# A change to a kernel

A Trainium2 kernel in raw Bass. Each change is traced through the code before it is run; then its result is given, and at the end why.

## The inputs

From the reference program:

~~~python
kernel_name = 'mk_gps_d1_gnn_r8_93bc4c'
~~~

The reference program's inputs, by name, type and shape:

~~~text
x: float32 [6250, 256]
src: int32 [106250]
dst: int32 [106250]
edge_weight: float32 [106250]
edge_weight_n2: float32 [106250]
L0_gnn_weight_low: float32 [256, 256]
L0_gnn_weight_high: float32 [256, 256]
L0_gnn_weight_mlp: float32 [256, 256]
L0_gnn_att_vec_low: float32 [256, 1]
L0_gnn_att_vec_high: float32 [256, 1]
L0_gnn_att_vec_mlp: float32 [256, 1]
L0_gnn_att_vec: float32 [3, 3]
L0_mix_w_qkv: float32 [256, 768]
L0_mix_b_qkv: float32 [768]
L0_mix_kln_g: float32 [32]
L0_mix_kln_b: float32 [32]
L0_mix_vln_g: float32 [32]
L0_mix_vln_b: float32 [32]
L0_mix_w1: float32 [256, 256]
L0_mix_b1: float32 [256]
L0_mix_w2: float32 [256, 256]
L0_mix_b2: float32 [256]
L0_ffn_attention_mask: float32 [8, 1, 1, 512]
L0_ffn_wr: float32 [256, 1]
L0_ffn_br: float32 [1]
L0_ffn_w1: float32 [256, 1024]
L0_ffn_b1: float32 [1024]
L0_ffn_w2: float32 [1024, 256]
L0_ffn_b2: float32 [256]
~~~

## The kernel

This version passes the check below. Parts that the changes do not touch are left out, as marked.

~~~python
from contextlib import ExitStack
import concourse.bass as bass
from concourse import mybir
F32 = mybir.dt.float32
F16 = mybir.dt.float16
I32 = mybir.dt.int32
U16 = mybir.dt.uint16
BF16 = mybir.dt.bfloat16
ALU = mybir.AluOpType
ACT = mybir.ActivationFunctionType
AX = mybir.AxisListType
P = 128
BK = 64
HALF = 8
H1, H2 = 13, 8
HG = 6
BB = 30
GS = 10
GROUPS = BB // GS
GC = 32
OFF = 2016
GR = 16
RR = 32
EPS = 1e-5
SENTINEL = -3.0e38
def ds(start, size):
    return bass.ds(start, size)
def wait(eng, sem, value):
    if isinstance(value, int) and value <= 0:
        return
    eng.wait_ge(sem, value)
def build(nc, a, out):
    N, D = a["x"].shape
    E = a["src"].shape[0]
    HID = a["L0_ffn_w1"].shape[1]
    T = -(-N // P)
    TAIL = N - (T - 1) * P
    NB = 2 * T
    KD = D // P
    KF = HID // P
    HEADS, HC = 8, 32
    G = -(-E // (P * BB))
    SLOTS = G * BB
    FULL = E // P
    REST = E - FULL * P
    PR = -(-(BB * P + NB) // GC)
    UNITS = GC // 2
    STEPS = PR * UNITS
    CAP = 2 * STEPS
    CHUNKS = G * STEPS
    NT = NB + 1
    NR = H1 * H2
    COLS = 2 * -(-(E + NB * G) // (2 * P))
    PAIRS = COLS // 2
    PBITS = (PAIRS - 1).bit_length()
    NG = -(-COLS // HALF)
    SCAT = 16 * UNITS
    KEEP = max(1, int(0.5 * N)) - 1
    EARLY = 3
    Q = T // 2
    NW = 27
    assert D == 256 and HID == 1024 and T == 49 and NB < NT <= NR and G % 2 == 0 and G == 28
    assert PR <= P and BB * P + NB - OFF <= 2048 and OFF % GC == 0 and BB % HG == 0 and FULL < SLOTS
    assert CHUNKS * 2 < 2 ** 17 and NG * HALF * P // 2 <= CHUNKS and (COLS - GR) % 2 == 0 and (NB * BK) // (BK * H2) < H1
    xn_dram = nc.dram_tensor("xn_rows", (N, D), F32).ap()
    rec_dram = nc.dram_tensor("sorted_records", (CHUNKS, 8), F32).ap()
    with ExitStack() as ctx:
        sems = {}
        def S(name):
            if name not in sems:
                sems[name] = ctx.enter_context(nc.semaphore(name))
            return sems[name]
        def sb(name, shape, dt=F32):
            return ctx.enter_context(nc.sbuf_tensor(name, shape, dt))
        AW = 24256
# ... lines 76 to 90 left out
            def __init__(self, at):
                self.at = at
            def take(self, shape, dt=F32):
                t = place_at(self.at, shape, dt)
                n = 1
                for m in shape[1:]:
                    n *= m
                self.at += n if dt in (F32, I32) else -(-n // 2)
                return t
# ... lines 100 to 104 left out
        MIXED = r1.at
# ... lines 106 to 120 left out
        SORTED = r1.at
        oh = r1.take([P, BB, NB], BF16)
        prod = r1.take([P, BB, NB + GS], F16)
        quot = r1.take([P, 2, GS, P])
        cell = r1.take([P, BB, GC], BF16)
        cellrec = r1.take([P, BB, GC * 4])
        steps = r1.take([P, STEPS], BF16)
        diag = r1.take([P, NB])
        rankf = r1.take([P, GROUPS * NB], F16)
        stage_rec = r1.take([P, 2, GC * 4])
        iota_q = r1.take([P, STEPS], U16)
        r2 = Region(first_use)
        w1m = r2.take([P, KD, D])
        w2m = r2.take([P, KD, D])
        wmlp = r2.take([P, KD, D])
        b2m = r2.take([P, D])
        b2m3 = r2.take([P, D], BF16)
        w1p = r2.take([P, KD, D])
        assert r2.at <= first_use + 11 * D
        r2 = Region(kn_at)
        fold = r2.take([P, 2, KD, P])
        wqt = r2.take([P, KD, D])
        r2 = Region(kn_at)
        ht = r2.take([P, 2, KD, P])
        ml = r2.take([P, 2, D])
        atm = place_at(sq_at, [P, KD, D])
        r2 = Region(MIXED)
        w1f = r2.take([P, KD, HID])
        w2f = r2.take([P, KF, D])
        wlow = r2.take([P, KD, D])
        whigh = r2.take([P, KD, D])
        att_rows = r2.take([P, 2, D])
        wr = r2.take([P, D])
        x1 = r2.take([P, D])
        x2n = r2.take([P, D])
        assert r2.at <= SORTED
        r2 = Region(SORTED)
        gring = r2.take([P, GR, D])
        msel = r2.take([P, 4, P])
        agg = r2.take([P, 2, D])
        aggt = r2.take([P, KD, 2, P])
        lh = r2.take([P, 2 * D])
        x2t = r2.take([P, KD, P])
        lg_prod = r2.take([P, 2, D])
        fh = r2.take([P, KF, P])
        cmpb = r2.take([P, 15, T])
        rring = r2.take([P, RR, 4])
        wkey = r2.take([P, T])
        keyi = r2.take([P, 4, T], I32)
        keyf = r2.take([P, 4, T])
        cand = r2.take([P, 15])
        cnt = r2.take([P, 15])
        thr = r2.take([P, 2, 5])
        mask = r2.take([P, T])
        lead = {"base": 0, "side": 0}
        def lead_take(where, shape, dt=F32):
            n = 1
            for m in shape[1:]:
                n *= m
            width = n if dt in (F32, I32) else -(-n // 2)
            at = lead[where]
            lead[where] = at + width
            assert lead[where] <= T * D
            flat = (base if where == "base" else side)[0:shape[0], at:at + width]
            if dt != F32:
                flat = flat.bitcast(dt)
            if len(shape) == 2:
                return flat
            names = "abc"[:len(shape) - 1]
            return flat.rearrange(f"p ({' '.join(names)}) -> p {' '.join(names)}", **dict(zip(names, shape[1:])))
        digit = lead_take("base", [P, 3, SLOTS], I32)
        h12 = lead_take("base", [P, 2, SLOTS], BF16)
        oh2 = lead_take("base", [P, SLOTS * H2], BF16)
        oh1 = lead_take("side", [P, SLOTS * H1], BF16)
        grid = lead_take("base", [P, H1, HG], I32)
        grid_eq = lead_take("base", [P, H1, HG])
        jmask = lead_take("base", [P, HG])
        hmask = lead_take("base", [P, H1])
        spread = lead_take("base", [P, H2, H1, H2])
        hsel = lead_take("base", [P, G * H2, HG])
        hcnt = lead_take("base", [P, G, H2])
        cnt_i = lead_take("base", [P, G], I32)
        cnt_b = lead_take("base", [P, G], I32)
        runs = lead_take("base", [P, G])
        runs_all = lead_take("base", [P, G])
        lposs = lead_take("base", [P, G])
        fill = lead_take("base", [P, G])
# ... lines 208 to 224 left out
        before = sb("before", [P, P], BF16)
# ... lines 226 to 279 left out
        bank = [ctx.enter_context(nc.psum_tensor(f"bank{i}", [P, 512], F32)) for i in range(8)]
        psT = [bank[2][:, 0:256], bank[2][:, 256:512]]
        RANKS = GROUPS * NB
        DEST = 320
        block = ctx.enter_context(nc.Block())
        def each_tile(eng, body, first_peeled=True):
            body(0, 0)
            body(0, 1)
            with eng.Fori(1, Q) as q:
                body(q, 0)
                body(q, 1)
            body(Q, 0)
        NORM = T // 4
        MIX = NORM + 2
        def schedule(eng, slot, normalise, middle, mix):
            def pair(it, tile, at):
                for par in range(2):
                    slot(2 * it + at + par, par, lambda t, *pieces, par=par: tile(
                        8 * it + 4 * par + t, 4 * it + 2 * par + t // 2, t % 2, *pieces))
            pair(0, normalise, 0)
            with eng.Fori(1, NORM // 2) as it:
                pair(it, normalise, 0)
            middle()
            pair(0, mix, MIX)
            with eng.Fori(1, NORM // 2) as it:
                pair(it, mix, MIX)
        def pair_ranges(eng, i):
            v = eng.value_load(packed[0:1, ds(i, 1)], min_val=0, max_val=2 ** (3 * PBITS) - 1)
            one = 2 ** PBITS
            return [eng.snap(e, min_val=0, max_val=PAIRS - 1) for e in (v % one, (v // one) % one, v // (one * one))]
        def bucket_pairs(eng, lo, hi, body):
            body(lo, 0, True)
            more = eng.snap(hi - lo, min_val=0, max_val=PAIRS - 1)
            twos = eng.snap(more // 2, min_val=0, max_val=PAIRS // 2)
            with eng.If(twos > 0):
                with eng.Fori(0, twos) as t:
                    body(lo + 2 * t + 1, 1, False)
                    body(lo + 2 * t + 2, 0, False)
            with eng.If(more % 2 > 0):
                body(hi, 1, False)
        def pipeline(eng, stage, before_end=None):
            stage(0, True, False, False, False)
            stage(1, True, True, False, False)
            stage(2, True, True, True, False)
            with eng.Fori(3, T) as i:
                stage(i, True, True, True, True)
            stage(T, False, True, True, True)
            stage(T + 1, False, False, True, True)
            if before_end is not None:
                before_end()
            stage(T + 2, False, False, False, True)
        def rows(dram, i, n=P):
            return dram[ds(i * P, n), :] if not isinstance(i, int) else dram[i * P:i * P + n, :]
        def last(q):
            return isinstance(q, int) and q == Q
        @block.sync
        def _(sp):
            sp.wait_ge(S("raw_padded"), 3)
            for k, name in ((0, "src"), (3, "dst"), (1, "edge_weight"), (2, "edge_weight_n2")):
                v = a[name]
                dst = raw[:, k, :].bitcast(I32) if k in (0, 3) else raw[:, k, :]
                sem = S("src_loaded") if k == 0 else S("raw_loaded")
                with nc.allow_non_contiguous_dma(reason="the few edges beyond whole columns"):
                    sp.dma_start(dst[:, 0:FULL], v[0:FULL * P].rearrange("(p t) -> p t", p=P)).then_inc(sem, 16)
                    sp.dma_start(dst[0:REST, FULL:FULL + 1], v[FULL * P:E].rearrange("(p t) -> p t", t=1)).then_inc(sem, 16)
            sp.dma_start(wqkv[:, :, :], a["L0_mix_w_qkv"].rearrange("(k p) n -> p k n", p=P)).then_inc(S("qkv_loaded"), 16)
            sp.dma_start(bqkv[:, :], a["L0_mix_b_qkv"].rearrange("(o n) -> o n", o=1).to_broadcast([P, 3 * D])).then_inc(S("qkv_loaded"), 16)
            def load_x(q, par):
                i = 2 * q + par
                wait(sp, S("xn_ready"), i - 1)
                n = TAIL if last(q) else P
                if last(q):
                    sp.wait_ge(S("tail_zeroed"), 1)
                sp.dma_start(xl[0:n, par, :], rows(a["x"], i, n)).then_inc(S(f"x_loaded{par}"), 16)
            def store_xn(q, par):
                i = 2 * q + par
                n = TAIL if last(q) else P
                sp.wait_ge(S("xn_ready"), i + 1)
                sp.dma_start(rows(xn_dram, i, n), xs[0:n, par, :]).then_inc(S(f"xn_stored{par}"), 16)
# ... lines 359 to 390 left out
            load_x(Q, 0)
            store_xn(Q - 1, 1)
            store_xn(Q, 0)
            sp.wait_ge(S("xn_stored0"), 16 * (Q + 1))
            sp.wait_ge(S("xn_stored1"), 16 * Q)
            def load_mix(q, par):
                i = 2 * q + par
                wait(sp, S("mix_read"), i - 1)
                n = TAIL if last(q) else P
                if isinstance(q, int) and q == 0:
                    sp.wait_ge(S("kv_summed"), 1)
                sp.dma_start(xs[0:n, par, :], rows(xn_dram, i, n)).then_inc(S(f"mix_loaded{par}"), 16)
                sp.dma_start(xl[0:n, par, :], rows(a["x"], i, n)).then_inc(S(f"mix_loaded{par}"), 16)
            each_tile(sp, load_mix)
            sp.wait_ge(S("mix_read"), T)
            sp.wait_ge(S("l3_ready"), T)
            for t, name in ((w1f, "L0_ffn_w1"), (w2f, "L0_ffn_w2"), (wlow, "L0_gnn_weight_low"), (whigh, "L0_gnn_weight_high")):
                sp.dma_start(t[:, :, :], a[name].rearrange("(k p) n -> p k n", p=P)).then_inc(S("ffn_loaded"), 16)
            sp.dma_start(x1[:, :], a["L0_ffn_b2"].rearrange("(o n) -> o n", o=1).to_broadcast([P, D])).then_inc(S("b2f_loaded"), 16)
            for k, name in enumerate(("L0_gnn_att_vec_low", "L0_gnn_att_vec_high")):
                sp.dma_start(att_rows[:, k, :], a[name].rearrange("d o -> o d").to_broadcast([P, D])).then_inc(S("rows_loaded"), 16)
            sp.dma_start(wr[:, :], a["L0_ffn_wr"].rearrange("d o -> o d").to_broadcast([P, D])).then_inc(S("rows_loaded"), 16)
            for par in range(2):
                sp.wait_ge(S(f"scattered{par}"), SCAT * (G // 2))
            def load_records(group, ring):
                src = rec_dram[ds(group * (P * HALF // 2), P * HALF // 2), :] if not isinstance(group, int) else \
                    rec_dram[group * P * HALF // 2:(group + 1) * P * HALF // 2, :]
                sp.dma_start(rring[:, ring * HALF:(ring + 1) * HALF, :].rearrange("p (t c) f -> p t (c f)", c=2),
                             src.rearrange("(t p) f -> p t f", p=P)).then_inc(S(f"records{ring}"), 16)
            for r in range(4):
                load_records(r, r)
            def relay(kk, u, columns=GR):
                k = 2 * kk + u
                for j in range(columns):
                    sp.wait_ge(S(f"gathered{j}"), 16 * k + 16)
                    sp.sem_inc(S("g_ready"), 1)
                    if j == GR // 2 - 1 and not (isinstance(k, int) and k == 0):
                        sp.wait_ge(S("pair_free"), 8 * k + 1)
                        for v in range(2):
                            if not (isinstance(k, int) and 2 * k + 2 + v >= NG):
                                load_records(2 * k + 2 + v, 2 * (1 - u) + v)
            relay(0, 0)
            relay(0, 1)
            with sp.Fori(1, COLS // RR) as kk:
                relay(kk, 0)
                relay(kk, 1)
            for u in range(-(-(COLS % RR) // GR)):
                relay(COLS // RR, u, min(GR, COLS % RR - u * GR))
            for g in range(T // 7):
                sp.wait_ge(S("out_ready"), 7 * (g + 1))
                t0, t1 = 7 * g, 7 * (g + 1)
                full = min(t1, T - 1)
                sp.dma_start(out[t0 * P:full * P, :].rearrange("(t p) d -> p t d", p=P),
                             base[:, t0 * D:full * D].rearrange("p (t d) -> p t d", d=D)).then_inc(S("out_stored"), 16)
            sp.dma_start(out[(T - 1) * P:N, :], base[0:TAIL, (T - 1) * D:T * D]).then_inc(S("out_stored"), 16)
            sp.wait_ge(S("out_stored"), 16 * (T // 7 + 1))
        @block.gpsimd
        def _(pool):
            def const(ins):
                ins.then_inc(S("const"), 1)
            pool.memset(raw[:, 0, :].bitcast(I32)[:, FULL:SLOTS], NB * BK).then_inc(S("raw_padded"), 1)
            pool.memset(raw[:, 3, :].bitcast(I32)[:, FULL:SLOTS], 0).then_inc(S("raw_padded"), 1)
            pool.memset(raw[:, 1:3, FULL:SLOTS], 0.0).then_inc(S("raw_padded"), 1)
            const(pool.iota(grid[:, :, :], pattern=[[HG, H1], [1, HG]], base=0, channel_multiplier=-1))
            const(pool.iota(ramp[:, :], pattern=[[1, NR]], base=0, channel_multiplier=0))
            const(pool.memset(ident[:, :], 0.0))
            const(pool.memset(ones_f[:, :], 1.0))
            const(pool.memset(ones_b[:, :], 1.0))
            const(pool.memset(before[:, :], 1.0))
            const(pool.memset(before_f[:, :], 1.0))
            const(pool.memset(halfdiff[:, :], 0.0))
# ... lines 462 to 466 left out
                                     base=0, pattern=[[-1, P]], channel_multiplier=1))
            const(pool.affine_select(out=before[:, :], in_=before[:, :], compare_op=ALU.is_ge, fill=0.0,
                                     base=-1, pattern=[[1, P]], channel_multiplier=-1))
            const(pool.affine_select(out=before_f[:, :], in_=before_f[:, :], compare_op=ALU.is_ge, fill=0.0,
                                     base=-1, pattern=[[1, P]], channel_multiplier=-1))
            const(pool.affine_select(out=halfdiff[:, :], in_=halfdiff[:, :], compare_op=ALU.not_equal, fill=0.5,
                                     base=0, pattern=[[-1, P]], channel_multiplier=1))
            pool.wait_ge(S("const"), 15)
            const(pool.affine_select(out=halfdiff[:, :], in_=halfdiff[:, :], compare_op=ALU.not_equal, fill=-0.5,
                                     base=1, pattern=[[-1, P]], channel_multiplier=1))
            pool.iota(iota_q[:, :], pattern=[[1, STEPS]], base=0, channel_multiplier=0,
                      allow_small_or_imprecise_dtypes=True).then_inc(S("steps_ready"), 1)
            def scatter(g, par):
                pool.wait_ge(S("rec_staged"), g + 1)
                pool.sem_inc(S("pool_tick"), 1)
                pool.wait_ge(S("idx_ready"), g + 1)
                pool.sem_inc(S("pool_tick"), 1)
                for u in range(UNITS):
                    pool.indirect_dma_start(
                        rec_dram, bass.IndirectOffsetOnAxis(ap=idx[0:PR, par, u:u + 1], axis=0),
                        stage_rec[0:PR, par, u * 8:(u + 1) * 8], None).then_inc(S(f"scattered{par}"), 16)
            with pool.Fori(0, G // 2) as it:
                scatter(2 * it, 0)
                scatter(2 * it + 1, 1)
            pool.wait_ge(S("xn_stored0"), 16 * (Q + 1))
            pool.wait_ge(S("xn_stored1"), 16 * Q)
            pool.wait_ge(S("mix_read"), T)
            pool.wait_ge(S("l3_ready"), T)
            def gather(kk, columns=RR):
                for v in range(columns):
                    if v % HALF == 0:
                        pool.wait_ge(S(f"records{v // HALF}"), 16 * kk + 16)
                        pool.sem_inc(S("pool_tick"), 1)
                    free = 16 * kk + v // 2 - GR // 2 + 2
                    if v % 2 == 0 and not (isinstance(free, int) and free <= 1):
                        pool.wait_ge(S("pair_free"), free)
                        pool.sem_inc(S("pool_tick"), 1)
                    pool.indirect_dma_start(
                        gring[:, v % GR, :], None, xn_dram,
                        bass.IndirectOffsetOnAxis(ap=rring[:, v, 3:4].bitcast(I32), axis=0)).then_inc(S(f"gathered{v % GR}"), 16)
            gather(0)
            with pool.Fori(1, COLS // RR) as kk:
                gather(kk)
            gather(COLS // RR, COLS % RR)
            pool.wait_ge(S("w_ready"), T)
            pool.affine_select(out=wkey[:, T - 1:T], in_=wall[:, T - 1:T], compare_op=ALU.is_ge, fill=SENTINEL,
                               base=TAIL - 1, pattern=[[0, 1]], channel_multiplier=-1).then_inc(S("w_masked"), 1)
        @block.vector
        def _(dve):
            chain = [0]
            def step(ins, do_wait=True):
                chain[0] += 1
                ins.then_inc(S("dve_step"), 1)
                if do_wait:
                    dve.wait_ge(S("dve_step"), chain[0])
            dve.wait_ge(S("raw_padded"), 3)
            dve.wait_ge(S("src_loaded"), 16 * 2)
            src_i = raw[:, 0, :].bitcast(I32)
            step(dve.tensor_scalar(digit[:, 0, :], src_i, 6, None, ALU.logical_shift_right), False)
            step(dve.tensor_scalar(digit[:, 1, :], src_i, 9, None, ALU.logical_shift_right), False)
            step(dve.tensor_scalar(digit[:, 2, :], src_i, 6, H2 - 1, ALU.logical_shift_right, ALU.bitwise_and))
            step(dve.tensor_copy(h12[:, 0, :], digit[:, 1, :]), False)
            step(dve.tensor_copy(h12[:, 1, :], digit[:, 2, :]))
            for k, (o, w) in enumerate(((oh1, H1), (oh2, H2))):
                ov = o.rearrange("p (g h j) -> p g h j", h=w, j=HG)
                for v in range(w):
                    dve.tensor_scalar(ov[:, :, v, :], h12[:, k, :].rearrange("p (g j) -> p g j", j=HG), float(v), None,
                                      ALU.is_equal).then_inc(S("digits_ready"), 1)
            dve.wait_ge(S("const"), 16)
            step(dve.tensor_scalar(grid_eq[:, :, :], grid[:, :, :], 0.0, None, ALU.is_equal), False)
            step(dve.tensor_copy(iota_b[:, :], ramp[:, :]), False)
            step(dve.memset(spread[:, :, :, :], 0.0))
            step(dve.tensor_reduce(jmask[:, :], grid_eq[:, :, :].rearrange("p h j -> p j h"), AX.X, ALU.add), False)
# ... lines 540 to 555 left out
            M = H1 * HG
            PER = 10
# ... lines 558 to 600 left out
            def one_hot(g):
                dve.tensor_scalar(diag[0:NB, :], ident[0:NB, 0:NB], lpo[0:NB, ds(g, 1)], None, ALU.mult)
                dve.tensor_tensor(oh[:, :, :], bkt[:, ds(g * BB, BB)].unsqueeze(2).to_broadcast([P, BB, NB]),
                                  iota_b[:, 0:NB].unsqueeze(1).to_broadcast([P, BB, NB]), ALU.is_equal).then_inc(S("oh_ready"), 1)
            def find_ties(g):
                b = bkt3[:, ds(g * GROUPS, GROUPS), :]
                dve.tensor_tensor(same4, b.unsqueeze(3).to_broadcast([P, GROUPS, GS, GS]),
                                  b.unsqueeze(2).to_broadcast([P, GROUPS, GS, GS]), ALU.is_equal).then_inc(S("same_set"), 1)
                dve.wait_ge(S("same_set"), g + 1)
                dve.tensor_tensor(prod4[:, :, :, NB:NB + GS], same4, earlier[:, :, :].unsqueeze(1).to_broadcast([P, GROUPS, GS, GS]),
                                  ALU.mult).then_inc(S("ties_set"), 1)
            def pick_rank(g):
                dve.wait_ge(S("rank_copied"), g + 1)
                dve.tensor_tensor(prod4[:, :, :, 0:NB], oh[:, :, :].rearrange("p (s j) b -> p s j b", s=GROUPS),
                                  rankf[:, :].rearrange("p (s b) -> p s b", s=GROUPS).unsqueeze(2).to_broadcast([P, GROUPS, GS, NB]),
                                  ALU.mult).then_inc(S("prod_set"), 1)
            def place(g, par):
                dve.wait_ge(S("prod_set"), g + 1)
                dve.wait_ge(S("ties_set"), g + 1)
                with nc.allow_low_precision(reason="whole numbers below 2 ** 13"):
                    dve.tensor_reduce(posi[:, :], prod[:, :, :], AX.X, ALU.add).then_inc(S("pos_set"), 1)
                dve.wait_ge(S("pos_set"), g + 1)
                dve.tensor_scalar(gci[:, :], posi[:, :], GC - 1, None, ALU.bitwise_and).then_inc(S("cell_set"), 1)
                dve.wait_ge(S("cell_set"), g + 1)
                if not (isinstance(g, int) and g < 2):
                    dve.wait_ge(S("quot_ready"), GROUPS * g - GROUPS)
                dve.tensor_tensor(p32[:, par, :], posi[:, :], gci[:, :], ALU.subtract).then_inc(S("pos_ready"), 1)
            def cells(g):
                dve.tensor_tensor(cell[:, :, :], gci[:, :].unsqueeze(2).to_broadcast([P, BB, GC]),
                                  ramp[:, 0:GC].unsqueeze(1).to_broadcast([P, BB, GC]), ALU.is_equal).then_inc(S("cell_hot"), 1)
            def cell_records(g):
                dve.wait_ge(S("cell_hot"), g + 1)
                wait(dve, S("quot_used"), GROUPS * g)
                dve.tensor_tensor(cellrec[:, :, :].rearrange("p t (c f) -> p t c f", f=4),
                                  cell[:, :, :].unsqueeze(3).to_broadcast([P, BB, GC, 4]),
                                  raw[:, :, ds(g * BB, BB)].rearrange("p f t -> p t f").unsqueeze(2).to_broadcast([P, BB, GC, 4]),
                                  ALU.mult).then_inc(S("cellrec_ready"), 1)
            def step_mask(g):
                wait(dve, S("dest_done"), g)
                dve.tensor_scalar(steps[0:NT, :], iota_q[0:NT, :], lq[0:NT, ds(g, 1)], None, ALU.is_ge).then_inc(S("steps_set"), 1)
            def destinations(g, par):
                dve.wait_ge(S("dest_done"), g + 1)
                if not (isinstance(g, int) and g < 2):
                    dve.wait_ge(S(f"scattered{par}"), (SCAT // 2) * (g - par))
                d = bank[0][0:PR, DEST:DEST + 2 * UNITS].rearrange("p (u c) -> p u c", c=2)
                dve.tensor_tensor(dtmp[0:PR, :], d[:, :, 0], qiota[0:PR, :], ALU.add).then_inc(S("dest_half"), 1)
                dve.wait_ge(S("dest_half"), g + 1)
                dve.tensor_tensor(idx[0:PR, par, :], dtmp[0:PR, :], d[:, :, 1], ALU.add).then_inc(S("idx_ready"), 1)
            def slot(g, par, tile, more=True):
                tile(0, lambda: pick_rank(g), lambda: place(g, par))
                tile(1, lambda: one_hot(g + 1) if more else None, lambda: step_mask(g))
                tile(2, lambda: cells(g), lambda: cell_records(g))
                tile(3, lambda: find_ties(g + 1) if more else None, lambda: destinations(g, par))
            def bare(t, first, second):
                first()
                second()
# ... lines 657 to 659 left out
            def three_parts(rows3, v, rest, part):
                step(dve.memset(rows3, 0.0))
                for k in range(3):
                    step(dve.tensor_copy(rows3[32 * k:32 * k + 1, :], v[32 * k:32 * k + 1, :]))
                    if k < 2:
                        step(dve.tensor_copy(part, v))
                        step(dve.tensor_tensor(rest, v, part, ALU.subtract))
                        v = rest
# ... lines 668 to 685 left out
            def scale_kv(i, par):
                dve.wait_ge(S("kv_rs"), i + 1)
                wait(dve, S("kv_added"), i - 1)
                dve.tensor_tensor(kn[:, par, :, :].rearrange("p s (h c) -> p h s c", h=HEADS),
                                  bank[3 + par][:, :].rearrange("p (h s c) -> p h s c", h=HEADS, s=2),
                                  kvs[:, 0, :].rearrange("p (h s) -> p h s", s=2).unsqueeze(3).to_broadcast([P, HEADS, 2, HC]),
                                  ALU.mult).then_inc(S("kn_ready"), 1)
            def kv_squares(i):
                dve.wait_ge(S("kv_sq"), i + 1)
                wait(dve, S("kn_ready"), i)
                dve.tensor_reduce(kvs[:, 0, :], sq[:, :].rearrange("p (g c) -> p g c", c=HC), AX.X, ALU.add).then_inc(S("kv_ss"), 1)
            def kv_variance(i):
                dve.wait_ge(S("kv_ss"), i + 1)
                dve.tensor_scalar(kvs[:, 1, :], kvs[:, 0, :], 1.0 / HC, EPS, ALU.mult, ALU.add).then_inc(S("kv_var"), 1)
            def kv_inverse(i):
                dve.wait_ge(S("kv_sd"), i + 1)
                dve.reciprocal(kvs[:, 0, :], kvs[:, 2, :]).then_inc(S("kv_rs"), 1)
            def normalise(i, q, par, first_piece, second_piece):
                zero = isinstance(i, int) and i == 0
                if last(q):
                    dve.wait_ge(S("xn_ready"), i)
# ... lines 707 to 709 left out
                dve.wait_ge(S("ln_stats"), i + 1)
                dve.sem_inc(S("dve_tick"), 1)
                dve.bn_aggr(mv[:, :], st6[:, :]).then_inc(S("ln_aggr"), 1)
                dve.wait_ge(S("ln_aggr"), i + 1)
                dve.tensor_scalar(sd[:, 0:1], mv[:, 1:2], EPS, None, ALU.add).then_inc(S("ln_var"), 1)
                first_piece()
                if not zero:
                    kv_squares(i - 1)
                    kv_variance(i - 1)
# ... lines 719 to 721 left out
                dve.wait_ge(S("ln_rs"), i + 1)
                if not (isinstance(q, int) and q == 0):
                    dve.wait_ge(S(f"xn_stored{par}"), 16 * q)
                    dve.wait_ge(S("xt_done"), i - 1)
                dve.tensor_scalar(xs[:, par, :], xl[:, par, :], mv[:, 0:1], sd[:, 0:1], ALU.subtract, ALU.mult).then_inc(S("xn_ready"), 1)
                if not zero:
                    kv_inverse(i - 1)
                    scale_kv(i - 1, 1 - par)
            def mix_out(i, q, par):
                dve.wait_ge(S(f"mix_loaded{par}"), 32 * q + 32)
                dve.tensor_tensor(tmp[:, :], xl[:, par, :], xs[:, par, :], ALU.add).then_inc(S("mix_sum"), 1)
                dve.wait_ge(S("mlp_ready"), i + 1)
                dve.tensor_tensor_reduce(out=ybuf[:, :], in0=ml[:, par, :], in1=att_mlp[:, :], scale=1.0, scalar=0.0,
                                         op0=ALU.mult, op1=ALU.add, accum_out=lg[:, 2:3]).then_inc(S("l3_sum"), 1)
                dve.wait_ge(S("mix_sum"), i + 1)
                dve.wait_ge(S("mix_psum"), i + 1)
                dve.tensor_tensor(base[:, ds(i * D, D)], tmp[:, :], bank[6 + par][:, 0:D], ALU.add).then_inc(S("mix_read"), 1)
                dve.wait_ge(S("l3_sum"), i + 1)
                dve.tensor_copy(l3[:, ds(i, 1)], lg[:, 2:3]).then_inc(S("l3_ready"), 1)
                dve.wait_ge(S("l3_ready"), i + 1)
            def mix(i, q, par, first_piece, second_piece):
                first_piece()
                if not (isinstance(i, int) and i == 0):
                    mix_out(i - 1, q if par == 1 else q - 1, 1 - par)
                second_piece()
            def middle():
                def first_slot(t, first_piece, second_piece):
                    if t == 0:
                        normalise(T - 1, Q, 0, first_piece, second_piece)
                    else:
                        bare(t, first_piece, second_piece)
                    if t == 1:
                        kv_squares(T - 1)
                        kv_variance(T - 1)
                        kv_inverse(T - 1)
                        scale_kv(T - 1, 0)
                    if t == 2:
                        fold_kv()
                def second_slot(t, first_piece, second_piece):
                    bare(t, first_piece, second_piece)
                    if t == 0:
                        fold_q()
                    if t == 1:
                        fold_w1()
# ... lines 766 to 797 left out
            def fold_q():
                dve.wait_ge(S("at_done"), 1)
                step(dve.tensor_copy(atm[:, :, :].rearrange("p j c -> p (j c)"), bank[7][:, :]), False)
                step(dve.tensor_copy(bp[:, :], bank[3][:, 0:KD]))
                for j in range(KD):
                    step(dve.tensor_tensor(atm[:, j, j * P:(j + 1) * P], atm[:, j, j * P:(j + 1) * P], ident[:, :], ALU.add))
                dve.memset(nr[:, :], 0.0).then_inc(S("at_ready"), 1)
            def fold_w1():
                dve.wait_ge(S("w1p_done"), 1)
                step(dve.tensor_copy(w1p[:, :, :].rearrange("p j c -> p (j c)"), bank[6][:, :]), False)
                step(dve.tensor_tensor(b1p[:, :], bank[3][:, 8:8 + KD], b1m[:, :], ALU.add))
                dve.memset(nr[:, 0:1], 0.0).then_inc(S("w1p_ready"), 1)
# ... lines 810 to 815 left out
            def select(b, pair, k, first):
                it = dve.snap(pair + b)
                gathered = dve.snap(2 * pair + 2)
                at = dve.snap((pair % (RR // 2)) * 8)
                flat = rring[:, :, :].rearrange("p s f -> p (s f)")
                free = dve.snap(2 * it + 2 if first else 2 * it)
                dve.wait_ge(S("g_ready"), gathered)
                dve.wait_ge(S("sel_used"), free)
                for j in range(2):
                    dve.scalar_tensor_tensor(msel[:, 2 * k + j, :].rearrange("p (v n) -> p v n", v=2), here_nodes[:, :, :],
                                             flat[:, ds(at + 4 * j, 1)],
                                             flat[:, ds(at + 4 * j + 1, 2)].unsqueeze(2).to_broadcast([P, 2, BK]),
                                             ALU.is_equal, ALU.mult).then_inc(S("sel_ready"), 1)
                if not first:
                    dve.sem_inc(S("pair_free"), 1)
            def bucket(b, lo, hi):
                if not (isinstance(b, int) and b == 0):
                    dve.wait_ge(S("sel_ready"), 2 * (lo + b) + 2)
                dve.tensor_scalar(here_nodes[:, :, :], io64[:, :].unsqueeze(1).to_broadcast([P, 2, BK]), nbase[:, ds(b, 1)], None,
                                  ALU.add).then_inc(S("nodes_set"), 1)
                dve.wait_ge(S("nodes_set"), b + 1)
                bucket_pairs(dve, lo, hi, lambda pair, k, first: select(b, pair, k, first))
            def post_a(i):
                n0 = 13 * i
                def nxt(ins, k):
                    ins.then_inc(S("pa"), 1)
                    dve.wait_ge(S("pa"), n0 + k)
# ... lines 843 to 865 left out
                nxt(dve.bn_stats(st6[:, :], x1[:, :]), 10)
                dve.sem_inc(S("dve_tick"), 1)
                nxt(dve.bn_aggr(mv[:, :], st6[:, :]), 11)
                dve.tensor_scalar(nr[:, 1:2], mv[:, 1:2], EPS, -0.5, ALU.add, ALU.mult)
# ... lines 870 to 872 left out
            def post_b(i):
                dve.wait_ge(S("x1_rs"), i + 1)
                wait(dve, S("xt_psum"), i)
                dve.tensor_scalar(x2n[:, :], x1[:, :], mv[:, 0:1], nr[:, 4:5], ALU.subtract, ALU.mult).then_inc(S("x2_ready"), 1)
                dve.wait_ge(S("x2_ready"), i + 1)
                dve.tensor_tensor(base[:, ds(i * D, D)], x1[:, :], x2n[:, :], ALU.add)
                dve.tensor_tensor_reduce(out=ybuf[:, :], in0=x2n[:, :], in1=wr[:, :], scale=1.0, scalar=0.0,
                                         op0=ALU.mult, op1=ALU.add, accum_out=nr[:, 5:6]).then_inc(S("w_sum"), 1)
                dve.wait_ge(S("w_sum"), i + 1)
                dve.tensor_scalar(wall[:, ds(i, 1)], nr[:, 5:6], br[:, 0:1], None, ALU.add).then_inc(S("w_ready"), 1)
                dve.wait_ge(S("w_ready"), i + 1)
            def stage(i, here, before1, before2, before3):
                if here:
                    dve.sem_inc(S("dve_tick"), 1)
                    lo, mid, hi = pair_ranges(dve, i)
                if before2:
                    post_b(i - 2)
                if here:
                    bucket(2 * i, lo, mid)
                if before1:
                    post_a(i - 1)
                if here:
                    bucket(2 * i + 1, mid, hi)
            dve.wait_ge(S("b2f_loaded"), 16)
            three_parts(b2f3[:, :], x1[:, :], x2n[:, :], ybuf[:, 0:D // 2].bitcast(BF16))
            dve.sem_inc(S("b2f_ready"), 1)
            step(dve.tensor_scalar(att_neg[:, :, :], att9[:, :].rearrange("p (a b) -> p b a", a=3), -1.0 / 12.0, None, ALU.mult))
            step(dve.memset(const_1_5[:, :], 1.5))
            dve.sem_inc(S("sel_ready"), 2)
            pipeline(dve, stage)
            step(dve.tensor_copy(wkey[:, 0:T - 1], wall[:, 0:T - 1]))
            dve.wait_ge(S("w_masked"), 1)
            wb = wkey[:, :].bitcast(I32)
            step(dve.tensor_scalar(keyi[:, 0, :], wb, 31, -2147483648, ALU.arith_shift_right, ALU.bitwise_or))
            step(dve.tensor_tensor(keyi[:, 1, :], wb, keyi[:, 0, :], ALU.bitwise_xor))
            step(dve.tensor_scalar(keyi[:, 2, :], keyi[:, 1, :], 16, None, ALU.logical_shift_right), False)
            step(dve.tensor_scalar(keyi[:, 3, :], keyi[:, 1, :], 65535, None, ALU.bitwise_and), False)
            step(dve.tensor_copy(iota15[:, :], iota_b[:, 1:16]))
            step(dve.tensor_copy(keyf[:, 0, :], keyi[:, 2, :]), False)
            step(dve.tensor_copy(keyf[:, 1, :], keyi[:, 3, :]), False)
            step(dve.memset(thr[:, :, :], 0.0))
            rounds = 0
            for part in range(2):
                key = keyf[:, 0 if part == 0 else 2, :]
                for r in range(4):
                    unit = float(16 ** (3 - r))
                    step(dve.tensor_scalar(cand[:, :], iota15[:, :], unit, thr[:, part, r:r + 1], ALU.mult, ALU.add))
                    step(dve.tensor_tensor(cmpb[:, :, :], key.unsqueeze(1).to_broadcast([P, 15, T]),
                                           cand[:, :].unsqueeze(2).to_broadcast([P, 15, T]), ALU.is_ge))
                    dve.tensor_reduce(cnt[:, :], cmpb[:, :, :], AX.X, ALU.add).then_inc(S("cnt_ready"), 1)
                    rounds += 1
                    dve.wait_ge(S("cnt_total"), rounds)
                    step(dve.tensor_scalar(kc[:, 0:15], bank[0][:, 0:15], float(KEEP), None, ALU.is_ge))
                    step(dve.tensor_reduce(kc[:, 15:16], kc[:, 0:15], AX.X, ALU.add))
                    step(dve.tensor_scalar(thr[:, part, r + 1:r + 2], kc[:, 15:16], unit, thr[:, part, r:r + 1], ALU.mult, ALU.add))
                if part == 0:
                    t = thr[:, 0, 4:5]
                    step(dve.tensor_scalar(keyf[:, 3, :], keyf[:, 0, :], t, 131072.0, ALU.is_gt, ALU.mult), False)
                    step(dve.tensor_scalar(keyf[:, 2, :], keyf[:, 0, :], t, None, ALU.is_equal))
                    step(dve.tensor_scalar(keyf[:, 1, :], keyf[:, 1, :], 1.0, None, ALU.add))
                    step(dve.tensor_tensor(keyf[:, 1, :], keyf[:, 1, :], keyf[:, 2, :], ALU.mult))
                    step(dve.tensor_tensor(keyf[:, 2, :], keyf[:, 1, :], keyf[:, 3, :], ALU.add))
                    step(dve.tensor_scalar(keyf[:, 2, :], keyf[:, 2, :], -1.0, None, ALU.add))
            t = thr[:, 1, 4:5]
            step(dve.tensor_scalar(mask[:, :], keyf[:, 2, :], t, None, ALU.is_gt), False)
            step(dve.tensor_scalar(keyf[:, 0, :], keyf[:, 2, :], t, None, ALU.is_equal), False)
            step(dve.tensor_scalar(eqb[:, :], keyf[:, 2, :], t, None, ALU.is_equal))
            step(dve.tensor_reduce(kc[:, 0:1], mask[:, :], AX.X, ALU.add))
            dve.tensor_scalar(kc[:, 1:2], kc[:, 0:1], 1.0, None, ALU.mult).then_inc(S("eq_ready"), 1)
            dve.wait_ge(S("eq_done"), 1)
            step(dve.tensor_copy(keyf[:, 1, :], bank[0][:, 128:128 + T]))
            step(dve.tensor_tensor_scan(keyf[:, 3, :], keyf[:, 1, :], ones_f[:, 0:T], 0.0, ALU.add, ALU.mult))
            step(dve.tensor_tensor(keyf[:, 3, :], keyf[:, 3, :], keyf[:, 1, :], ALU.subtract))
            step(dve.tensor_tensor(keyf[:, 3, :], keyf[:, 3, :], bank[0][:, 64:64 + T], ALU.add))
            step(dve.tensor_scalar(keyf[:, 3, :], keyf[:, 3, :], bank[0][:, 200:201], float(KEEP), ALU.add, ALU.is_lt))
            step(dve.tensor_tensor(keyf[:, 3, :], keyf[:, 3, :], keyf[:, 0, :], ALU.mult))
            step(dve.tensor_tensor(mask[:, :], mask[:, :], keyf[:, 3, :], ALU.add))
            dve.wait_ge(S("y_ready"), T)
            with dve.Fori(0, T) as i:
                dve.scalar_tensor_tensor(base[:, ds(i * D, D)], side[:, ds(i * D, D)], mask[:, ds(i, 1)],
                                         base[:, ds(i * D, D)], ALU.mult, ALU.add).then_inc(S("out_ready"), 1)
        @block.scalar
        def _(act):
            def quotients(g, s, par):
                at = (par + s) % 2
                act.wait_ge(S("pos_ready"), g + 1)
                wait(act, S("quot_used"), GROUPS * g + s - 1)
                for j in range(GS):
                    ins = act.activation(quot[:, at, j, :], iota32[:, :], ACT.Abs, bias=p32[:, par, s * GS + j:s * GS + j + 1], scale=-1.0)
                ins.then_inc(S("quot_dist"), 1)
                act.wait_ge(S("quot_dist"), GROUPS * g + s + 1)
                act.activation(quot[:, at, :, :].rearrange("p j q -> p (j q)"), quot[:, at, :, :].rearrange("p j q -> p (j q)"),
                               ACT.Relu, bias=ones_f[:, 0:1], scale=-1.0).then_inc(S("quot_ready"), 1)
            def copy_rank(g):
                act.wait_ge(S("rank_ready"), g + 1)
                wait(act, S("prod_set"), g)
                act.activation(rankf[:, :], bank[0][:, 0:RANKS], ACT.Copy).then_inc(S("rank_copied"), 1)
            def stage_records(g, par):
                wait(act, S("quot_used"), GROUPS * g + GROUPS)
                if not (isinstance(g, int) and g < 2):
                    act.wait_ge(S(f"scattered{par}"), (SCAT // 2) * (g - par))
                moved = bank[1][:, par * P:(par + 1) * P].rearrange("p (c f) -> p c f", f=4)
                staged = stage_rec[:, par, :].rearrange("p (c f) -> p c f", f=4)
                act.activation(staged[:, :, 0:3], moved[:, :, 0:3], ACT.Copy)
                act.activation(staged[:, :, 3:4].bitcast(I32), moved[:, :, 3:4], ACT.Copy).then_inc(S("rec_staged"), 1)
            def slot(g, par, tile, more=True):
                no_batch = isinstance(g, int) and g == 0
                tile(0, lambda: None, lambda: quotients(g, 0, par))
                tile(1, lambda: stage_records(g - 1, 1 - par) if not no_batch else None, lambda: quotients(g, 1, par))
                tile(2, lambda: copy_rank(g + 1) if more else None, lambda: None)
                tile(3, lambda: None, lambda: quotients(g, 2, par))
            def bare(t, first, second):
                first()
                second()
            def dense_ln(i, q, par, first_piece, second_piece):
                first_piece()
                act.wait_ge(S("ln_var"), i + 1)
                act.activation(sd[:, 1:2], sd[:, 0:1], ACT.Sqrt).then_inc(S("ln_sd"), 1)
                if not (isinstance(i, int) and i == 0):
                    kv_sqrt(i - 1)
                act.wait_ge(S("xt_done"), i + 1)
                act.activation(xt[:, par, :, :].rearrange("p k n -> p (k n)"), psT[par], ACT.Copy).then_inc(S("xt_ready"), 1)
                second_piece()
                act.wait_ge(S("kv_psum"), i + 1)
                wait(act, S("kv_ss"), i)
                act.activation(sq[:, :], bank[3 + par][:, :], ACT.Square).then_inc(S("kv_sq"), 1)
            def kv_sqrt(i):
                act.wait_ge(S("kv_var"), i + 1)
                act.activation(kvs[:, 2, :], kvs[:, 1, :], ACT.Sqrt).then_inc(S("kv_sd"), 1)
# ... lines 1002 to 1015 left out
            def middle():
                def first_slot(t, first_piece, second_piece):
                    if t == 0:
                        dense_ln(T - 1, Q, 0, first_piece, second_piece)
                    else:
                        bare(t, first_piece, second_piece)
                    if t == 1:
                        kv_sqrt(T - 1)
                slot(NORM, 0, first_slot)
                slot(NORM + 1, 1, bare)
                act.wait_ge(S("w1p_ready"), 1)
# ... lines 1027 to 1031 left out
            def gelu(i, part):
                act.wait_ge(S("f1_psum"), 2 * i + part + 1)
                for f in range(part * KF // 2, (part + 1) * KF // 2):
                    act.activation(fh[:, f, :], bank[4 + part][:, (f % 4) * P:(f % 4 + 1) * P], ACT.Gelu_apprx_tanh,
                                   bias=b1f[:, f:f + 1]).then_inc(S("fh_ready"), 1)
# ... lines 1037 to 1082 left out
        def _(pe):
            def mm(out_, lhsT, rhs, start, stop, **kw):
                return pe.matmul(out_, lhsT, rhs, start=start, stop=stop, **kw)
            M = H1 * HG
            W = H2 * HG
            PER = 10
# ... lines 1089 to 1107 left out
            def ranks(g):
                pe.wait_ge(S("oh_ready"), g + 1)
                wait(pe, S("idx_ready"), g - 1)
                R = bank[0][:, 0:RANKS]
# ... lines 1112 to 1115 left out
                for s in range(GROUPS - 1):
                    for j in range(GS):
                        ins = mm(R[:, (s + 1) * NB:], ones_b[:, :], oh[:, s * GS + j, :].unsqueeze(1).to_broadcast([P, GROUPS - 1 - s, NB]),
                                 False, s == GROUPS - 2 and j == GS - 1, skip_group_check=True)
                ins.then_inc(S("rank_ready"), 1)
            def chunk_dests(g, more):
                pe.wait_ge(S("steps_set"), g + 1)
                pe.wait_ge(S("rank_copied"), g + 2 if more else G)
                sv = steps[:, :].rearrange("p (q u) -> p u q", u=UNITS)
                dg = dig[:, :, :].rearrange("p g c -> p (g c)")
                for u in range(UNITS):
                    ins = mm(bank[0][0:PR, DEST + 2 * u:DEST + 2 * u + 2], sv[0:NT, u, :], dg[0:NT, ds(2 * g, 2)], True, True, skip_group_check=True)
                ins.then_inc(S("dest_done"), 1)
            def permute(g, s, par):
                pe.wait_ge(S("quot_ready"), GROUPS * g + s + 1)
                if s == 0:
                    pe.wait_ge(S("cellrec_ready"), g + 1)
                    wait(pe, S("rec_staged"), g)
                for j in range(GS):
                    ins = mm(bank[1][:, par * P:(par + 1) * P], quot[:, (par + s) % 2, j, :], cellrec[:, s * GS + j, :],
                             s == 0 and j == 0, s == GROUPS - 1 and j == GS - 1, skip_group_check=True)
                ins.then_inc(S("quot_used"), 1)
            def slot(g, par, tile, more=True):
                no_batch = isinstance(g, int) and g == 0
                def both():
                    permute(g, 0, par)
                    permute(g, 1, par)
                tile(0, lambda: permute(g - 1, 2, 1 - par) if not no_batch else None)
                tile(1, lambda: ranks(g + 1) if more else None)
                tile(2, lambda: chunk_dests(g, more))
                tile(3, both)
            def bare(t, piece):
                piece()
# ... lines 1149 to 1166 left out
            def add_kv(i, par, n):
                pe.wait_ge(S("kn_ready"), i + 1)
                for j in range(KD):
                    k_j = kn[0:n, par, 0, j * P:(j + 1) * P]
                    v_j = kn[0:n, par, 1, j * P:(j + 1) * P]
                    mm(bank[5][:, j * P:(j + 1) * P], k_j, v_j, False, False, skip_group_check=True)
                    mm(bank[5][:, D + j:D + j + 1], k_j, ones_f[0:n, 0:1], False, False, skip_group_check=True)
                    ins = mm(bank[5][:, D + KD + j:D + KD + j + 1], v_j, ones_f[0:n, 0:1], False, False, skip_group_check=True)
                ins.then_inc(S("kv_added"), 1)
# ... lines 1176 to 1193 left out
            def mix_end(i, par):
                wait(pe, S("mix_read"), i - 1)
                mm(bank[6 + par][:, 0:D], ones_b[0:65, :], b2m3[0:65, :], True, False)
                pe.wait_ge(S("h_ready"), 2 * i + 2)
                for f in range(KD):
                    ins = mm(bank[6 + par][:, 0:D], ht[:, par, f, :], w2m[:, f, :], False, f == KD - 1)
                ins.then_inc(S("mix_psum"), 1)
# ... lines 1201 to 1216 left out
            def fold_q():
                pe.wait_ge(S("at_ready"), 1)
                for k in range(KD):
                    for j in range(KD):
                        mm(bank[6][:, k * D:(k + 1) * D], atm[:, j, k * P:(k + 1) * P], w1m[:, j, :], j == 0, j == KD - 1)
                for f in range(KD):
                    for j in range(KD):
                        ins = mm(bank[3][:, 8 + f:9 + f], w1m[:, j, f * P:(f + 1) * P], bp[:, j:j + 1], j == 0, j == KD - 1)
                ins.then_inc(S("w1p_done"), 1)
            def kv_tail():
                add_kv(T - 1, 0, TAIL)
                W = D + 2 * KD
                mm(bank[5][:, 0:W], zero_b[:, 0:P], zero_b[:, 0:W], False, True, skip_group_check=True).then_inc(S("kv_summed"), 1)
            def middle():
                def first_slot(t, piece):
                    if t == 0:
                        normalise(T - 1, Q, 0, piece)
                    else:
                        piece()
                    if t == 1:
                        kv_tail()
                    if t == 2:
                        fold_kv()
                def second_slot(t, piece):
                    piece()
                    if t == 0:
                        fold_q()
# ... lines 1244 to 1254 left out
            def sum_pair(b, pair, k, first, acc):
                ready = pe.snap(2 * (pair + b) + 2)
                at = (pair % (GR // 2)) * (2 * D)
                gathered = [gring[:, :, :].rearrange("p s d -> p (s d)")[:, ds(at + j * D, D)] for j in range(2)]
                for j in range(2):
                    pe.wait_ge(S("sel_ready"), ready + j + 1)
                    mm(acc[:, 0:D], msel[:, 2 * k + j, :], gathered[j], first and j == 0, False, skip_group_check=True).then_inc(S("sel_used"), 1)
            def bucket(b, lo, hi, acc, done):
                bucket_pairs(pe, lo, hi, lambda pair, k, first: sum_pair(b, pair, k, first, acc))
                mm(acc[:, 0:1], zero_b[:, 0:P], zero_b[:, 0:1], False, True, skip_group_check=True).then_inc(S(done), 1)
            def up(part):
                for f in range(part * KF // 2, (part + 1) * KF // 2):
                    for k in range(KD):
                        ins = mm(bank[4 + part][:, (f % 4) * P:(f % 4 + 1) * P], w1f[:, k, f * P:(f + 1) * P], x2t[:, k, :],
                                 k == 0, k == KD - 1)
                return ins
            def down(lo, hi):
                for f in range(lo, hi):
                    ins = mm(bank[7][:, 0:D], fh[:, f, :], w2f[:, f, :], False, f == KF - 1)
                return ins
# ... lines 1275 to 1312 left out
            def count_total(r):
                pe.wait_ge(S("cnt_ready"), r + 1)
                mm(bank[0][:, 0:15], ones_f[:, :], cnt[:, :], True, True).then_inc(S("cnt_total"), 1)
            def search_early():
                for r in range(EARLY):
                    count_total(r)
# ... lines 1319 to 1325 left out
_INS = ["x", "src", "dst", "edge_weight", "edge_weight_n2",
# ... lines 1327 to 1331 left out
def kernel(**inputs):
# ... lines 1333 to 1337 left out
    for name in _INS:
        v = np.ascontiguousarray(inputs[name])
        arrays[f"in_{name}"] = v
        args[name] = nc.dram_tensor(f"in_{name}", v.shape, mybir.dt.from_np(v.dtype), kind="ExternalInput").ap()
    out = nc.dram_tensor("out_0", inputs["x"].shape, F32, kind="ExternalOutput").ap()
# ... lines 1343 to 1346 left out
~~~

## The check

Each version is built for the chip and then run in the instruction-level simulator with its race detector on. The run must end, and the outputs must be finite and agree with the reference within bounds. A version can fail by a data race, a semaphore race, a deadlock, NaN or inf, wrong values, a read of memory that it has not written, or a refusal by the build. The simulator fills memory that was never written with NaN and refuses most reads of bytes that still belong to an earlier tile.

## Change 1, to the kernel above

~~~diff
--- before.py
+++ after.py
@@ -11,7 +11,7 @@
 AX = mybir.AxisListType
 P = 128
 BK = 64
-HALF = 8
+HALF = 16
 H1, H2 = 13, 8
 HG = 6
 BB = 30
@@ -19,8 +19,8 @@
 GROUPS = BB // GS
 GC = 32
 OFF = 2016
-GR = 16
-RR = 32
+GR = 32
+RR = 64
 EPS = 1e-5
 SENTINEL = -3.0e38
 def ds(start, size):
@@ -153,6 +153,15 @@
         wr = r2.take([P, D])
         x1 = r2.take([P, D])
         x2n = r2.take([P, D])
+        cmpb = r2.take([P, 15, T])
+        rring = r2.take([P, RR, 4])
+        wkey = r2.take([P, T])
+        keyi = r2.take([P, 4, T], I32)
+        keyf = r2.take([P, 4, T])
+        cand = r2.take([P, 15])
+        cnt = r2.take([P, 15])
+        thr = r2.take([P, 2, 5])
+        mask = r2.take([P, T])
         assert r2.at <= SORTED
         r2 = Region(SORTED)
         gring = r2.take([P, GR, D])
@@ -163,15 +172,6 @@
         x2t = r2.take([P, KD, P])
         lg_prod = r2.take([P, 2, D])
         fh = r2.take([P, KF, P])
-        cmpb = r2.take([P, 15, T])
-        rring = r2.take([P, RR, 4])
-        wkey = r2.take([P, T])
-        keyi = r2.take([P, 4, T], I32)
-        keyf = r2.take([P, 4, T])
-        cand = r2.take([P, 15])
-        cnt = r2.take([P, 15])
-        thr = r2.take([P, 2, 5])
-        mask = r2.take([P, T])
         lead = {"base": 0, "side": 0}
         def lead_take(where, shape, dt=F32):
             n = 1
@@ -421,11 +421,11 @@
                 load_records(r, r)
             def relay(kk, u, columns=GR):
                 k = 2 * kk + u
-                for j in range(columns):
-                    sp.wait_ge(S(f"gathered{j}"), 16 * k + 16)
-                    sp.sem_inc(S("g_ready"), 1)
-                    if j == GR // 2 - 1 and not (isinstance(k, int) and k == 0):
-                        sp.wait_ge(S("pair_free"), 8 * k + 1)
+                for j in range(columns // 2):
+                    sp.wait_ge(S(f"gathered{j}"), 32 * k + 32)
+                    sp.sem_inc(S("g_ready"), 2)
+                    if j == GR // 4 - 1 and not (isinstance(k, int) and k == 0):
+                        sp.wait_ge(S("pair_free"), 16 * k + 1)
                         for v in range(2):
                             if not (isinstance(k, int) and 2 * k + 2 + v >= NG):
                                 load_records(2 * k + 2 + v, 2 * (1 - u) + v)
@@ -497,13 +497,13 @@
                     if v % HALF == 0:
                         pool.wait_ge(S(f"records{v // HALF}"), 16 * kk + 16)
                         pool.sem_inc(S("pool_tick"), 1)
-                    free = 16 * kk + v // 2 - GR // 2 + 2
+                    free = 32 * kk + v // 2 - GR // 2 + 2
                     if v % 2 == 0 and not (isinstance(free, int) and free <= 1):
                         pool.wait_ge(S("pair_free"), free)
                         pool.sem_inc(S("pool_tick"), 1)
                     pool.indirect_dma_start(
                         gring[:, v % GR, :], None, xn_dram,
-                        bass.IndirectOffsetOnAxis(ap=rring[:, v, 3:4].bitcast(I32), axis=0)).then_inc(S(f"gathered{v % GR}"), 16)
+                        bass.IndirectOffsetOnAxis(ap=rring[:, v, 3:4].bitcast(I32), axis=0)).then_inc(S(f"gathered{v % GR // 2}"), 16)
             gather(0)
             with pool.Fori(1, COLS // RR) as kk:
                 gather(kk)
~~~

### Trace

1. The diff, hunk by hunk.
 - Constants: `HALF` 8→16, `GR` 16→32, `RR` 32→64. They set the sizes of `gring` and `rring`, `NG`, and the moduli in `select` and `sum_pair`.
 - SBUF: `cmpb`, `rring`, `wkey`, `keyi`, `keyf`, `cand`, `cnt`, `thr` and `mask` move from the region at `SORTED` to the end of the region at `MIXED`.
 - `relay`: 16 steps per pass instead of one per column, waits of `32 * k + 32`, `g_ready` raised by 2, and the record reload gated on `pair_free` 16k+1.
 - `gather`: `free` starts at `32 * kk`, and semaphore `gathered{v % GR // 2}` is shared by two columns.

2. Assertions. PR = ceil(3938/32) = 124, UNITS = 16, STEPS = 1984, CHUNKS = 28·1984 = 55552. G = 28 gives E from 103681 to 107520, so COLS lies in 832..862 and NG in 52..54. `NG * HALF * P // 2` is at most 54·1024 = 55296, below 55552. `(COLS - GR) % 2` stays 0. The assertions hold.

3. Shapes of a record load. A group is 1024 rows of 8 floats, viewed as p=128, t=8, f=8. The destination is 16 slots of 4 floats, viewed as t=8, (c f)=8. Four initial loads fill slots 0–63, which is exactly RR. Shapes match.

4. Space above `SORTED`, in fp32 words. New list: gring 8192, msel 512, agg 512, aggt 512, lh 512, x2t 256, lg_prod 512, fh 1024, in all 12032. The sorting list at the same base is 1470+1620+2560+480+3840+992+98+147+256+992 = 12455. The new list ends inside the extent that the arena already carries.

5. Space at `MIXED`. The old list is 2048+2048+512+512+512+256+256+256 = 6400. The moved block is 735+256+49+196+196+15+15+10+49 = 1521, giving 7921. `assert r2.at <= SORTED` guards it, but the distance from MIXED to SORTED is in lines left out, so the total cannot be closed. If it were short, the build would refuse; no printed line shows that it is.

6. Who else owns the bytes of the moved block? Occupants below `SORTED` are mixing buffers. The first writer is `load_records`, issued on SP after `mix_read` ≥ T, `l3_ready` ≥ T and both `scattered` waits. The FFN weight loads into the same region rely on the first two. `wkey`, `keyf` and the rest are written after the pipeline. `x1` and `x2n` lie below the block. Nothing printed touches the block in between; the placement of `ybuf` is unseen and is not guessed.

7. Does the larger `gring` hit live sorting data? It now covers oh, prod, quot, cell and part of cellrec. Gathers wait on `records`, loaded only after SP saw every scatter complete. A last scatter needs `rec_staged`, after `quot_used` of the last permute, and `idx_ready`, after `dest_done`. So quot, cellrec, steps and stage_rec have been consumed. `fh` at 11008–12032 overlaps diag, rankf, stage_rec and iota_q; it is written after `f1_psum`, later still. Closed by the `scattered` waits.

8. Selection indices. `at = (pair % (RR // 2)) * 8` is pair % 32 times 8, ending at 256 = 64·4. In `sum_pair`, (pair % 16)·512 ends at 8192 = 32·256. Both wrap at the ring ends.

9. What does `pair_free` promise? A non-first select of pair p raises it to p. `sel_ready` starts at 2 and PE waits for 2(pair+b)+2+j+1. The non-first wait of 2·it and first wait of 2·it+2 fit a `sel_used` that also starts at 2 (its line is not printed): value f then means pairs up to f−2 are finished. Pair P overwrites pair P−16 and needs f = P−14. The code has 32kk + v//2 − 16 + 2. At kk=0, v=30 the value is 1 and skipped; at v=32 it is 2, so pair 0 is finished. At kk=1, v=0 it is 18, so pair 16 is finished and slots 0, 1 are free. The odd column shares the wait.

10. Can a shared `gathered` semaphore pass early? The Trainium skill's DMA page warns that two DMAs in flight on one semaphore can fill each other's count. Here columns 0 and 1 add 16 each, and the wait is 32: both must be complete. Could columns 32 and 33 add before that? They need `pair_free` 2, hence select of pair 2, hence `g_ready` 6, hence the completed wait on gathered0 at 32. At k=1 the wait is 64, at k=25 it is 832; the same chain holds. The wait always equals every increment issued so far, so no partial count can meet it.

11. Record reload. At k=1, j=7, SP waits for 17: pairs up to 15 are finished, which used groups 0 and 1; it loads groups 4 and 5 into rings 0 and 1. At k=2 it waits for 33 and loads 6 and 7 into rings 2 and 3, old groups 2 and 3, pairs 16–31. Gathers reading those indices are complete before `g_ready`, and their DVE reads precede the finished matmuls. No overwrite is early.

12. Deadlock? At k=1, j=7, `g_ready` is 32+16 = 48. Select 17 needs 36. Reaching column 47 needs group 2, initially loaded, and `pair_free` 9, available with `g_ready` 20. Gather kk=1 at v=0 waits `records0` ≥ 32, met by group 4 at k=1. Generally select 16k+1 needs 32k+4 against 32k+16 given. It progresses.

13. Last trips. COLS//64 = 13 for the whole range. Loop kk=12, u=1 has k=25 and loads groups 52, 53, ending at row 55296, inside 55552. The tail gather needs records0 at 16·13+16 = 224: groups 0,4,…,52 make 14 loads, 224. Tail relay k=26 asks for groups 54, 55, skipped by `>= NG`. Columns up to 30 are even, so `columns // 2` loses none. If COLS is 832 the tail is empty and the last loads are merely unused. The last gather asks for `pair_free` PAIRS−15, less than the old PAIRS−7, and a tail relay reaching j=7 asks for 16k+1 ≤ PAIRS−7. Neither demands more than before.

14. Legality. `sem_inc` by 2 is used on DVE already; each indirect DMA keeps its per-partition index and 256-word row. More gathers may queue, up to 32 of 128 rows; the Trainium skill's hang page warns of descriptor overflow in the Pool carveout, but gives no count that 32 such gathers exceed.

15. Forecast. No printed line yields a race, a stall or a wrong index. The riskiest access is the reuse of `gring` under paired `gathered` semaphores, closed by `pool.wait_ge(S("pair_free"), free)` together with the full 32k+32 wait. The residual risk is the unseen room below `SORTED` and unseen aliases there. A pass is expected.

Verdict before the run: it passes the check (chance of passing: 80 in 100).

### Result

The version passed the check. It also gave the right result on a Trainium2 chip.

## Why change 1 passed

A near version deadlocked:

~~~text
DeadlockException: Deadlock detected!
simulate(): machine quiescent with 8 timeline(s) still parked — deadlock:
  The program has branches, so an instruction said to be still to come may never run.
  Core 0: PL is stuck at I-716 (EventSemaphore, just before kernel.py:504): records4 (Sem151) is 0 and must be >= 16. Nothing found on this core adds to it.
  Core 0: SP is stuck at I-254 (EventSemaphore): gathered0 (Sem126) is 32 and must be >= 64. PL I-721 (DMACopy, kernel.py:504) would add 16, but comes 3 instructions after I-716, where PL is stuck; 7 more instructions would add to it.
[cut]
~~~

From that version to this one:

~~~diff
--- before.py
+++ after.py
@@ -12,5 +12,5 @@
 P = 128
 BK = 64
-HALF = 8
+HALF = 16
 H1, H2 = 13, 8
 HG = 6
~~~

The place that could most easily break is the record ring. It has four loads in flight, and that number is a literal in code the change leaves alone. `for r in range(4):` fills rings 0 to 3, and `load_records(2 * k + 2 + v, 2 * (1 - u) + v)` can only name rings 0 to 3. Pool waits on `records{v // HALF}` for v below `RR`, so `RR // HALF` must be 4. `HALF = 16` with `RR = 64` keeps 64 / 16 = 4; the passing kernel before the change had 32 / 8 = 4.

The near version keeps `RR = 64` with `HALF = 8`, so `v // HALF` runs to 7. Columns 0 to 31 use records0 to records3 and are gathered. At v = 32 Pool waits for records4, which the message gives as 0 against 16, with nothing found that adds to it. Columns 0 and 1 brought gathered0 to 32. SP has finished its first relay, since it now asks gathered0 for 64, which is the wait at k = 1, j = 0: 32 · 1 + 32 = 64. Those increments come from gathers behind Pool's wait.

The rule comes from the code, and the message confirms it. With four rings the reloads also balance: records0 needs 16 · 13 + 16 = 224 at the tail, and groups 0, 4, …, 52 give 14 loads.

The trace in hindsight. Step 3 decided it: four initial loads fill slots 0–63, "which is exactly RR". Steps 11 to 13 add that reloads stay on rings 0 to 3 and that records0 reaches 224. 

Step 9 takes the start value of `sel_used` from a line not printed. Step 5 could not form the room below `SORTED`; 6400 + 1521 = 7921 words are right, and the successful build settles that the assert held. Step 6 left the place of `ybuf` open. The check and the correct chip result show no harm from an alias there, nor from the descriptor load that step 14 raised.

To carry over. When a ring's length and its group size both change, check that their quotient still equals the number of ring parts that the loader's literals fill and refill, since each wait on a part needs a load that signals it.
